# A change to a kernel

A Trainium2 kernel in raw Bass. Each change is traced through the code before it is run; then its result is given, and at the end why.

## The inputs

The reference program's inputs, by name, type and shape:

~~~text
L0_attn_x: float32 [2, 1024, 256]
L0_attn_Wq: float32 [2048, 256]
L0_attn_Wk: float32 [512, 256]
L0_attn_Wv: float32 [512, 256]
L0_attn_Wo: float32 [256, 2048]
L0_ffn_w_gate: float32 [256, 1024]
L0_ffn_w_up: float32 [256, 1024]
L0_ffn_w_down: float32 [1024, 256]
L0_c: float32 [2, 256]
L0_wmod: float32 [256, 1536]
L1_attn_Wk: float32 [256, 256]
L1_attn_Wv: float32 [256, 256]
L1_attn_Wo: float32 [256, 256]
L1_attn_ln_gamma: float32 [256]
L1_attn_ln_beta: float32 [256]
L1_ffn_gate_w: float32 [256, 8]
L1_ffn_w1: float32 [8, 256, 128]
L1_ffn_b1: float32 [8, 128]
L1_ffn_w2: float32 [8, 128, 256]
L1_ffn_b2: float32 [8, 256]
L1_ffn_shared_w1: float32 [256, 256]
L1_ffn_shared_b1: float32 [256]
L1_ffn_shared_w2: float32 [256, 256]
L1_ffn_shared_b2: float32 [256]
L1_c: float32 [2, 256]
L1_wmod: float32 [256, 1536]
~~~

## The kernel

This version passes the check below. Parts that the changes do not touch are left out, as marked.

~~~python
from contextlib import ExitStack
import numpy as np
import concourse.bass as bass
from concourse import mybir
F32 = mybir.dt.float32
F32R = mybir.dt.float32r
BF16 = mybir.dt.bfloat16
U32 = mybir.dt.uint32
ALU = mybir.AluOpType
ACT = mybir.ActivationFunctionType
AX = mybir.AxisListType
P = 128
B, S, D = 2, 1024, 256
KD = D // P
NC = S // P
# ... lines 16 to 20 left out
QKV = (H + 2 * KVH) * HD
DEN_EPS = 1e-6
VW = HD + 1
FI = 1024
# ... lines 25 to 27 left out
MB = 16
NMB = P // MB
INV_N = 2.0 / (MB * TD)
E, EH = 8, 128
GT = 4
NG = NT // GT
WCH = 512
# ... lines 35 to 37 left out
def nth(b, n):
    return n * B + (b + 1 - B)
# ... lines 40 to 42 left out
class Program:
# ... lines 44 to 47 left out
    def run(self):
        nc = self.nc
        def sb(name, shape, dt=F32):
            return self.keep.enter_context(nc.sbuf_tensor(name, shape, dt))
        self.x = sb("x_sb", [P, NT, D])
        self.ident = sb("ident", [P, P])
# ... lines 54 to 60 left out
        self.g_stats, self.g_mv = sb("g_stats", [P, GT, 6]), sb("g_mv", [P, GT, 2])
        self.g_veps, self.g_rstd = sb("g_veps", [P, GT]), sb("g_rstd", [P, GT])
        self.g_xn = sb("g_xn", [P, GT, D])
        self.w_in = [self.sem(f"w_in{i}") for i in range(QKV // WCH)]
# ... lines 65 to 75 left out
    def load_chunk(self, sp, n, src, width=WCH):
# ... lines 77 to 79 left out
    def chunk_high(self, engine, n, col, width=WCH):
        engine.wait_ge(self.w_in[n % len(self.w_in)], 16 * (n // len(self.w_in) + 1))
        if n:
            engine.wait_ge(self.w_half, n)
        dst = self.w_hi[:, :, col:col + width]
        if engine.engine == self.nc.scalar.engine:
            i = engine.activation(dst, self.raw(n, width), ACT.Copy)
        else:
            i = engine.tensor_copy(dst, self.raw(n, width))
        i.then_inc(self.w_half, 1)
    def chunk_low(self, dve, n, col, width=WCH):
        cols = slice(col, col + width)
        dve.wait_ge(self.w_half, n + 1)
        dve.tensor_tensor(self.w_lo[:, :, cols], self.raw(n, width), self.w_hi[:, :, cols].bitcast(F32), ALU.subtract
                          ).then_inc(self.w_ready, 1)
# ... lines 95 to 97 left out
    def modulation(self, l, wmod, scond, wide, sems, mod_ps, gate_ps, gmag, gneg):
        mod_t, gate_b, s = self.mod_t, self.gate_b, sems
# ... lines 100 to 122 left out
        def dve_gates(dve):
# ... lines 124 to 127 left out
            dve.scalar_tensor_tensor(gate_b[:, l].rearrange("p g b d -> p g (b d)"), gneg, -1.0, gmag,
                                     ALU.add, ALU.mult).then_inc(s["gate_done"], 1)
# ... lines 130 to 137 left out
    def group_norm(self, s):
        x, stats, mv, veps, rstd, xn = self.x, self.g_stats, self.g_mv, self.g_veps, self.g_rstd, self.g_xn
        def norms(dve, g):
            for i in range(GT):
                dve.bn_stats(stats[:, i, :], x[:, g * GT + i, :]).then_inc(s["stat_done"], 1)
            for i in range(GT):
                dve.wait_ge(s["stat_done"], g * GT + i + 1)
                dve.bn_aggr(mv[:, i, :], stats[:, i, :]).then_inc(s["aggr_done"], 1)
        def rstd_of(pool, g):
            pool.wait_ge(s["aggr_done"], GT * (g + 1))
            pool.tensor_tensor(veps[:], mv[:, :, 1], self.eps[:].broadcast_to([P, GT]), ALU.add).then_inc(s["veps_done"], 1)
            pool.wait_ge(s["veps_done"], g + 1)
            pool.tensor_tensor(rstd[:], veps[:], self.half[:].broadcast_to([P, GT]), ALU.pow).then_inc(s["rstd_done"], 1)
        def centre(dve, g):
            dve.wait_ge(s["rstd_done"], g + 1)
            if g:
                dve.wait_ge(s["turn_full"], KD * g)
            for i in range(GT):
                dve.tensor_scalar(xn[:, i, :], x[:, g * GT + i, :], mv[:, i, 0:1], rstd[:, i:i + 1],
                                  ALU.subtract, ALU.mult).then_inc(s["xn_done"], 1)
        return norms, rstd_of, centre
    def scan_norm_ops(self):
# ... lines 160 to 164 left out
        def x_aggregate(dve, b):
            dve.bn_aggr(mv[:, 0, b, :], stats[:, 0, b, :]).then_inc(s["x_aggr"], 1)
# ... lines 167 to 171 left out
        def x_centre(dve, c, b, n):
            dve.wait_ge(s["x_rstd"], nth(b, n))
            dve.tensor_scalar(xn[:, b], x[:, bass.ds(c + b * NC, 1), :].rearrange("p o d -> p (o d)"),
                              mv[:, 0, b, 0:1], rstd[:, 0, b:b + 1], ALU.subtract, ALU.mult).then_inc(s["xn_done"], 1)
# ... lines 176 to 178 left out
    def attention_phase(self):
        nc, a = self.nc, self.a
        x, ident, mod_t, gate_b, half, eps = self.x, self.ident, self.mod_t, self.gate_b, self.half, self.eps
        NW = QKV // WCH
        RI = 1 + KVH
        with ExitStack() as ctx:
            def sb(name, shape, dt=F32):
                return ctx.enter_context(nc.sbuf_tensor(name, shape, dt))
# ... lines 187 to 240 left out
            def _(sp):
# ... lines 242 to 265 left out
            def _(pool):
                pool.memset(ident[:], 0.0).then_inc(s["ident_zero"], 1)
# ... lines 268 to 277 left out
                def rstd_of(n, b):
                    pool.wait_ge(s["aggr_done"], n)
                    pool.tensor_tensor(veps[:, b:b + 1], mv[:, b, 1:2], eps[:], ALU.add).then_inc(s["veps_done"], 1)
                    pool.wait_ge(s["veps_done"], n)
                    pool.tensor_tensor(rstd[:, b:b + 1], veps[:, b:b + 1], half[:], ALU.pow).then_inc(s["rstd_done"], 1)
# ... lines 283 to 301 left out
            def _(act):
                def drain_turn(c, b, j, dst, src):
                    n = turn_item(c, b, j)
                    act.wait_ge(s["turn_full"], n + 1)
                    act.activation(dst, src, ACT.Copy).then_inc(s["turn_free"], 1)
# ... lines 307 to 352 left out
            def _(dve):
# ... lines 354 to 357 left out
                def norm(t, b):
                    dve.bn_stats(stats[:, b, :], x[:, t, :]).then_inc(s["stat_done"], 1)
                def aggregate(b):
                    dve.bn_aggr(mv[:, b, :], stats[:, b, :]).then_inc(s["aggr_done"], 1)
                def centre(t, n, b):
                    dve.wait_ge(s["rstd_done"], n)
                    dve.tensor_scalar(xn[:, b, :], x[:, t, :], mv[:, b, 0:1], rstd[:, b:b + 1],
                                      ALU.subtract, ALU.mult).then_inc(s["xn_done"], 1)
                def split(n, parity, drained):
                    dve.wait_ge(s["turn_free"], drained)
                    dve.tensor_copy(h_hi[:, parity], h[:, parity]).then_inc(s["hi_done"], 1)
                    dve.wait_ge(s["hi_done"], n)
                    dve.tensor_tensor(h_lo[:, parity], h[:, parity], h_hi[:, parity].bitcast(F32),
                                      ALU.subtract).then_inc(s["hl_done"], 1)
                def rope(item, parity, bank, c, n, first=False):
# ... lines 373 to 382 left out
                    dve.tensor_tensor(t2[:, parity].rearrange("p (g u d) -> p g u d", u=2, d=HD // 2),
                                      halves[:, :, ::-1, :], ss.broadcast_to([P, REP, 2, HD // 2]),
                                      ALU.mult).then_inc(s["proj_free"], 1)
# ... lines 386 to 399 left out
                dve.wait_ge(s["stat_done"], B)
# ... lines 401 to 426 left out
                def step(c, b, nxt, norm_on):
                    nb = 1 - b
                    nc_ = c + b
                    def masked(g):
                        dve.wait_ge(s["score_full"], at(c, b, KVH, g + 1))
                        dve.tensor_tensor(am[:, g % 2].rearrange("p (r t) -> p r t", r=REP),
                                          score[:, g % 2, :].rearrange("p (r t) -> p r t", r=REP),
                                          causal[:].unsqueeze(1).broadcast_to([P, REP, P]),
                                          ALU.mult).then_inc(s["score_free"], 1)
                    def normalise(g):
# ... lines 437 to 443 left out
                        dve.tensor_tensor(on[:, g % 2].rearrange("p (k h d) -> p k h d", k=2, h=2),
                                          pairs[:, :, :, 0:HD],
                                          rden[:].rearrange("p (k h) -> p k h", k=2).unsqueeze(3)
                                          .broadcast_to([P, 2, 2, HD]), ALU.mult).then_inc(s["num_free"], 1)
# ... lines 448 to 456 left out
                    if norm_on:
                        norm(bass.ds(c + (b * NC + 1), 1), b)
                        dve.wait_ge(s["stat_done"], at(c, b, 1, 3))
# ... lines 460 to 500 left out
                    if last(c, b):
                        dve.wait_ge(s["x_done"], NT - 1)
# ... lines 503 to 506 left out
                    dve.tensor_tensor(dx[:], proj[:, b, 0:D],
                                      gate_b[:, 0, 0, b, :], ALU.mult).then_inc(s["proj_free"], 1)
                    dve.wait_ge(s["proj_free"], 2 + n + 1)
                    xt = x[:, bass.ds(c + b * NC, 1), :].rearrange("p o d -> p (o d)")
                    dve.tensor_tensor(xt, xt, dx[:], ALU.add).then_inc(s["x_done"], 1)
# ... lines 512 to 515 left out
            def _(pe):
# ... lines 517 to 520 left out
                def norm_turn(n, parity, bank, norms):
                    pe.wait_ge(s["xn_done"], norms)
# ... lines 523 to 537 left out
                pe.wait_ge(s["hl_done"], 1)
# ... lines 539 to 548 left out
                def step(c, b, nxt, norm_on):
# ... lines 550 to 586 left out
                    if nxt:
                        pe.wait_ge(s["hl_done"], at(c, b, 1, 2))
# ... lines 589 to 622 left out
    def ffn_phase(self):
        nc, a = self.nc, self.a
        x, ident, mod_t, gate_b = self.x, self.ident, self.mod_t, self.gate_b
# ... lines 626 to 631 left out
        self.t_stats, self.t_mv, self.t_veps, self.t_rstd, self.t_xn, self.blocks, self.ident_n, self.rows_of = [
            self.keep.enter_context(nc.sbuf_tensor(n, shape, F32)) for n, shape in (
                ("t_stats", [P, 2, B, 6]), ("t_mv", [P, 2, B, 2]), ("t_veps", [P, 2, B]), ("t_rstd", [P, 2, B]),
                ("t_xn", [P, B, D]), ("head_blocks", [P, P]), ("ident_n", [P, P]), ("rows_of", [P, NMB]))]
        self.scan_s = {n: self.sem("t_" + n) for n in "x_stat x_aggr x_veps x_rstd xn_done const_step".split()}
        with ExitStack() as ctx:
            def sb(name, shape, dt=F32):
                return ctx.enter_context(nc.sbuf_tensor(name, shape, dt))
# ... lines 640 to 667 left out
            NCH = QKV // WCH + 2 * FI // WCH
# ... lines 669 to 672 left out
            def _(sp):
# ... lines 674 to 684 left out
            def _(pool):
                const_step = self.scan_s["const_step"]
                blocks, rows_of = self.blocks, self.rows_of
                rstd_of(pool, 1)
                pool.memset(blocks[:], INV_N).then_inc(const_step, 1)
# ... lines 690 to 702 left out
                def add_rows(g):
                    for i in range(GT):
                        n = g * GT + i
                        pool.wait_ge(s["dx_done"], n + 1)
                        pool.tensor_tensor(x[:, n, :], x[:, n, :], dx[:, n % 2], ALU.add).then_inc(s["x_done"], 1)
# ... lines 708 to 716 left out
            def _(act):
                def drain_norm(g):
                    b = g * GT // NC
                    for k in range(KD):
                        act.wait_ge(s["turn_full"], KD * g + k + 1)
                        if g:
                            act.wait_ge(s["hl_done"], g)
                        act.activation(h[:, k, :], turn[:, k, :], ACT.Identity,
                                       bias=mod_t[:, 0, SB_ * KD + k, b:b + 1],
                                       scale=mod_t[:, 0, CB * KD + k, b:b + 1]).then_inc(s["h_done"], 1)
# ... lines 727 to 747 left out
            def _(dve):
                def split(g):
                    dve.wait_ge(s["h_done"], KD * (g + 1))
                    dve.tensor_copy(h_hi[:, g % 2], h[:]).then_inc(s["hi_done"], 1)
                    dve.wait_ge(s["hi_done"], g + 1)
                    dve.tensor_tensor(h_lo[:, g % 2], h[:], h_hi[:, g % 2].bitcast(F32), ALU.subtract
                                      ).then_inc(s["hl_done"], 1)
# ... lines 755 to 788 left out
                def out_rows(g, i):
# ... lines 790 to 792 left out
                    if n >= 2:
                        dve.wait_ge(s["x_done"], n - 1)
                    dve.tensor_tensor(dx[:, n % 2], rows[:, n % 2, 0:D], gate_b[:, 0, 1, b, :], ALU.mult
# ... lines 796 to 800 left out
                for g in range(NG):
                    for m in range(NM):
# ... lines 803 to 807 left out
                        dve.tensor_tensor(hid[:, g % 2, m], up[:, n % 2, :], sg[:, n % 2], ALU.mult
# ... lines 809 to 814 left out
                        if g == 2 and m == 3:
                            self.split_chunk(dve, NCH, WKV)
# ... lines 817 to 830 left out
                dve.wait_ge(s["x_done"], NC + 1)
# ... lines 832 to 842 left out
            def _(pe):
                def norm_turn(g):
                    pe.wait_ge(s["xn_done"], GT * (g + 1))
                    for k in range(KD):
                        if g:
                            pe.wait_ge(s["h_done"], KD * (g - 1) + k + 1)
                        for i in range(GT):
                            t = pe.transpose(turn[:, k, i * P:(i + 1) * P], xn[:, i, k * P:(k + 1) * P], ident[:])
# ... lines 851 to 873 left out
                for g in range(NG):
                    pe.wait_ge(s["hl_done"], g + 1)
# ... lines 876 to 883 left out
                pe.wait_ge(s["h_done"], KD * NG)
# ... lines 885 to 894 left out
    def scan_phase(self):
        nc, a = self.nc, self.a
        x, ident, mod_t, gate_b, half, eps = self.x, self.ident, self.mod_t, self.gate_b, self.half, self.eps
        NH = E + 2
        self.moe_s = self.group_sems("m_", "const_made logit_full logit_kept top_step gate_step ratio_done gates_done "
                                     "gturn_full gturn_done hid_full act_done shared_full shared_kept expert_full "
                                     "acc_step dx_done x_done out_done")
        self.e_h, self.e_h_hi, self.e_h_lo = [
# ... lines 903 to 905 left out
        self.moe_small = [self.keep.enter_context(nc.sbuf_tensor(n, shape, F32)) for n, shape in (
            ("w2_sb", [P, NH, D]), ("b1_sb", [P, NH]), ("b2_sb", [P, D]), ("gate_w_sb", [P, KD, E]))]
        with ExitStack() as ctx:
            def sb(name, shape, dt=F32):
                return ctx.enter_context(nc.sbuf_tensor(name, shape, dt))
# ... lines 911 to 915 left out
            NCH = self.chunks
            blocks, ident_n = self.blocks, self.ident_n
            stats, mv, veps, rstd = self.t_stats, self.t_mv, self.t_veps, self.t_rstd
            U = B * KD
            UP = P // U
            xn, zn = self.t_xn, sb("t_zn", [P, B, D])
            h = sb("t_h", [P, B, KD, P])
            h_hi, h_lo = sb("t_h_hi", [P, B, KD, P], F32R), sb("t_h_lo", [P, B, KD, P], F32R)
            t1, t2 = sb("t_rope_cos", [P, B, D]), sb("t_rope_sin", [P, B, D])
# ... lines 925 to 931 stand in the diff
            dx = sb("t_dx", [P, B, D])
            kv_ps = ps("kv_ps", [P, B, 512])
            turn, z_ps = ps("t_turn", [P, 512]), ps("z_ps", [P, 512])
            g_ps = ps("g_ps", [P, U, 512])
            kv_dram = nc.dram_tensor("kv_scratch", (2, B, P, KD * 2 * P), F32, kind="Internal").ap()
            u_dram = nc.dram_tensor("u_scratch", (2, B, P, D), F32, kind="Internal").ap()
            def sems(name):
                return self.sem("t_" + name)
# ... lines 940 to 946 stand in the diff
            z_stat, z_aggr, z_rstd, zn_done = sems("z_stat"), sems("z_aggr"), sems("z_rstd"), sems("zn_done")
            zv_done = sems("z_veps")
            xn_turned, zn_turned, k_turned = sems("xn_turned"), sems("zn_turned"), sems("k_turned")
            h_done, hi_done, hl_done, o_done = sems("h_done"), sems("hi_done"), sems("hl_done"), sems("o_done")
            proj_full, rope_done, kr_done = sems("proj_full"), sems("rope_done"), sems("kr_done")
            rows_full, dx_done, x_done = sems("rows_full"), sems("dx_done"), sems("x_done")
            kv_out, kv_in, u_out, u_in = [[sems(f"{name}{b}") for b in range(B)] for name in ("kv_out", "kv_in", "u_out", "u_in")]
            block = ctx.enter_context(nc.Block())
            def tile(c, b):
                return bass.ds(c + b * NC, 1)
            def flat(ap):
                return ap.rearrange("p o d -> p (o d)")
            def unit(b, k, rows=MB):
                return slice(UP * (b * KD + k), UP * (b * KD + k) + rows)
            @block.sync
            def _(sp):
                def kv_rows(c, b):
# ... lines 964 to 966 left out
                    sp.dma_start(kv_dram[q, b], kv[:, q, b].rearrange("p k u e -> p (k u e)")).then_inc(kv_out[b], 16)
                    if c >= 2:
                        sp.wait_ge(g_full, 1 + (c - 1) * NMB)
                        sp.wait_ge(u_done, (c - 1) * NMB)
                    sp.wait_ge(kv_out[b], 16 * (c + 1))
                    for k in range(KD):
                        src = kv_dram[q, b].rearrange("(n s) (k d) -> k s n d", n=NMB, k=KD)[k]
                        sp.dma_start(kv_r[unit(b, k), q].rearrange("s n u e -> s n (u e)"), src).then_inc(kv_in[b], 16)
                def u_rows_out(c):
                    q = c % 2
                    sp.wait_ge(u_done, (c + 1) * NMB)
                    for b in range(B):
# ... lines 979 to 989 stand in the diff
                w2, b1, b2, gw = self.moe_small
                sp.dma_start(gw[:], a["gw"].rearrange("(k p) n -> p k n", p=P)).then_inc(self.moe_in, 16)
                sp.dma_start(b1[:], a["b1"]).then_inc(self.moe_in, 16)
                sp.wait_ge(zeroed, 3)
                sp.dma_start(b2[0:E + 1, :], a["b2"]).then_inc(self.moe_in, 16)
# ... lines 995 to 1000 stand in the diff
                    if c == 0:
                        sp.dma_start(w2[:], a["w2"].rearrange("(m p) n -> p m n", p=P)).then_inc(self.moe_in, 16)
                    if c in (1, 2, 3):
# ... lines 1004 to 1010 stand in the diff
                pool.memset(k_t[:, :, U * P:U * P + MB], 0.0).then_inc(zeroed, 1)
                def low(c, b):
# ... lines 1013 to 1023 stand in the diff
                    pool.wait_ge(zv_done, nth(b, c + 1))
                    pool.tensor_tensor(rstd[:, 1, b:b + 1], veps[:, 1, b:b + 1], half[:], ALU.pow).then_inc(z_rstd, 1)
                def add_rope(c, b):
                    pool.wait_ge(rope_done, nth(b, c + 1))
                    if c >= 2:
                        pool.wait_ge(k_turned, nth(b, c - 1))
                        pool.wait_ge(kv_out[b], 16 * (c - 1))
                    pool.tensor_tensor(kv[:, c % 2, b, :, 0], t1[:, b].rearrange("p (k e) -> p k e", k=KD),
                                       t2[:, b].rearrange("p (k e) -> p k e", k=KD), ALU.add).then_inc(kr_done, 1)
                def add_rows(c, b):
                    pool.wait_ge(dx_done, nth(b, c + 1))
                    xt = flat(x[:, tile(c, b), :])
                    pool.tensor_tensor(xt, xt, dx[:, b], ALU.add).then_inc(x_done, 1)
# ... lines 1037 to 1045 left out
                for c in range(NC):
                    prev, nxt, ahead = c > 0, c + 1 < NC, c + 2 < NC
# ... lines 1048 to 1050 left out
                    if nxt:
                        add_rope(c + 1, 0)
                    if prev:
                        for b in range(B):
# ... lines 1055 to 1074 stand in the diff
                    add_rows(NC - 2, b)
                for b in range(B):
                    z_rstd_of(NC - 1, b)
                for b in range(B):
                    add_rows(NC - 1, b)
            @block.scalar
            def _(act):
                def drain_norm(c, b):
                    act.wait_ge(xn_turned, nth(b, c + 1))
                    if c:
                        act.wait_ge(hl_done, nth(b, c))
# ... lines 1086 to 1088 left out
                    i.then_inc(h_done, 1)
                def high(c, b):
                    act.wait_ge(h_done, nth(b, c + 1))
                    if c:
                        act.wait_ge(proj_full, nth(b, c))
                    act.activation(h_hi[:, b], h[:, b], ACT.Copy).then_inc(hi_done, 1)
# ... lines 1095 to 1102 left out
                def keep_v(c, b):
                    act.wait_ge(rope_done, nth(b, c + 1))
                    if c >= 2:
                        act.wait_ge(z_kept, nth(b, c - 1))
                    act.activation(kv[:, c % 2, b, :, 1], kv_ps[:, b, D:2 * D].rearrange("p (k e) -> p k e", k=KD), ACT.Copy
                                   ).then_inc(v_kept, 1)
                def keep_k(c, b):
                    act.wait_ge(k_turned, nth(b, c + 1))
                    if c >= 2:
                        act.wait_ge(z_full, (c - 1) * NMB)
                    act.activation(k_t[:, c % 2, b * D:(b + 1) * D], kv_ps[:, b, 0:D], ACT.Copy).then_inc(kt_done, 1)
# ... lines 1114 to 1124 left out
                for c in range(NC):
                    nxt, ahead = c + 1 < NC, c + 2 < NC
# ... lines 1127 to 1129 left out
                    if nxt:
                        for b in range(B):
                            keep_v(c + 1, b)
                        for b in range(B):
                            keep_k(c + 1, b)
                    if ahead:
# ... lines 1136 to 1145 stand in the diff
            @block.vector
            def _(dve):
                def residual(c, n):
                    i = c * NMB + n
                    dve.wait_ge(z_full, i + 1)
                    if n == 0:
                        for b in range(B):
                            dve.wait_ge(kv_in[b], 16 * KD * (c + 1))
                            if c >= 2:
                                dve.wait_ge(u_out[b], 16 * KD * (c - 1))
                    dve.tensor_tensor(u_r[:, c % 2, n], kv_r[:, c % 2, n, 1], z_ps[:, 0:P], ALU.subtract).then_inc(u_done, 1)
                def new_w(i):
                    dve.wait_ge(g_full, i + 1)
                    dve.tensor_tensor(w[:], g_ps[:, :, 0:P], blocks[:].unsqueeze(1).broadcast_to([P, U, P]), ALU.mult
                                      ).then_inc(w_done, 1)
                def z_norm(c, b):
                    dve.wait_ge(z_kept, nth(b, c + 1))
                    dve.bn_stats(stats[:, 1, b, :], zs[:, b]).then_inc(z_stat, 1)
                def z_aggregate(c, b):
                    dve.wait_ge(z_stat, nth(b, c + 1))
                    dve.bn_aggr(mv[:, 1, b, :], stats[:, 1, b, :]).then_inc(z_aggr, 1)
                def z_centre(c, b):
# ... lines 1168 to 1170 left out
                    dve.tensor_scalar(zn[:, b], zs[:, b], mv[:, 1, b, 0:1], rstd[:, 1, b:b + 1],
                                      ALU.subtract, ALU.mult).then_inc(zn_done, 1)
                def out_rows(c, b):
                    dve.wait_ge(rows_full, nth(1, c + 1))
                    if c:
                        dve.wait_ge(x_done, nth(b, c))
                    dve.tensor_tensor(dx[:, b], turn[:, b * D:(b + 1) * D], gate_b[:, 1, 0, b, :], ALU.mult).then_inc(dx_done, 1)
                def rope_cos(c, b):
# ... lines 1179 to 1183 left out
                    dve.tensor_tensor(t1[:, b].rearrange("p (g d) -> p g d", d=hd),
                                      kv_ps[:, b, 0:D].rearrange("p (g d) -> p g d", d=hd), cc, ALU.mult)
                def rope_sin(c, b):
                    hd = TD // 2
                    ss = sin[:, bass.ds(c, 1), :].rearrange("p o (u d) -> p (o u) d", u=2).unsqueeze(1)
# ... lines 1189 to 1194 stand in the diff
                for b in range(B):
                    x_aggregate(dve, b)
                new_w(0)
                dve.wait_ge(xn_turned, nth(1, 1))
# ... lines 1199 to 1204 left out
                for c in range(NC):
                    prev, nxt, ahead = c > 0, c + 1 < NC, c + 2 < NC
                    def beside_g(n):
# ... lines 1208 to 1213 left out
                        if n == 2 and nxt:
                            rope_sin(c + 1, 0)
                        if n == 3 and nxt:
                            rope_cos(c + 1, 1)
                        if n == 4 and ahead:
                            x_centre(dve, c + 2, 1, c + 3)
                        if n == 5 and prev:
                            z_norm(c - 1, 1)
                        if n == 6 and c >= 2:
# ... lines 1223 to 1230 stand in the diff
                        if n == 1 and nxt:
                            rope_cos(c + 1, 0)
                        if n == 2 and ahead:
                            dve.wait_ge(xn_turned, nth(1, c + 2))
                            x_centre(dve, c + 2, 0, c + 3)
                        if n == 3 and nxt:
                            rope_sin(c + 1, 1)
                        if n == 4 and prev:
                            z_norm(c - 1, 0)
                        if n == 5:
                            if prev:
                                for b in range(B):
                                    z_aggregate(c - 1, b)
                            if c >= 2:
# ... lines 1245 to 1255 stand in the diff
                        if c * NMB + n + 1 < NC * NMB:
                            new_w(c * NMB + n + 1)
                        beside_z(n)
                for b in range(B):
# ... lines 1260 to 1269 left out
            def _(pe):
                def norm_turn(c):
                    for b in range(B):
                        pe.wait_ge(xn_done, nth(b, c + 1))
                        if c >= 1:
                            pe.wait_ge(kt_done, nth(b, c))
                        for k in range(KD):
                            t = pe.transpose(kv_ps[:, b, k * P:(k + 1) * P], xn[:, b, k * P:(k + 1) * P], ident[:])
                        t.then_inc(xn_turned, 1)
                def out_turn(c):
# ... lines 1280 to 1282 left out
                    for b in range(B):
                        for k in range(KD):
                            t = pe.transpose(turn[:, b * D + k * P:b * D + (k + 1) * P], zn[:, b, k * P:(k + 1) * P], ident[:])
                    t.then_inc(zn_turned, 1)
                def k_turn(c, b):
                    pe.wait_ge(kr_done, nth(b, c + 1))
                    pe.wait_ge(v_kept, nth(b, c + 1))
                    for k in range(KD):
                        t = pe.transpose(kv_ps[:, b, k * P:(k + 1) * P], kv[:, c % 2, b, k, 0], ident[:])
                    t.then_inc(k_turned, 1)
                def project(c, b, i):
                    hh, ww = [(h_hi, w_hi), (h_hi, w_lo), (h_lo, w_hi)][i]
                    if i == 0:
                        pe.wait_ge(hi_done, nth(b, c + 1))
                    if i == 2:
                        pe.wait_ge(hl_done, nth(b, c + 1))
# ... lines 1299 to 1309 left out
                def values(c, n):
                    pe.wait_ge(w_done, c * NMB + n + 1)
# ... lines 1312 to 1315 left out
                    for j in range(U):
                        col = j * P + n * MB
                        mm = pe.matmul(z_ps[UP * j:UP * (j + 1), 0:P], k_t[:, c % 2, col:col + UP], w[:, j],
                                       start=True, stop=True)
                    mm.then_inc(z_full, 1)
                def gradient(c, n):
                    pe.wait_ge(u_done, c * NMB + n + 1)
                    if n == 0:
                        for b in range(B):
                            pe.wait_ge(kv_in[b], 16 * KD * (c + 1))
                    for j in range(U):
                        rows = slice(UP * j, UP * j + MB)
                        mm = pe.matmul(g_ps[:, j, 0:P], kv_r[rows, c % 2, n, 0], u_r[rows, c % 2, n],
                                       start=False, stop=False, skip_group_check=True)
                    mm.then_inc(g_full, 1)
                for j in range(U):
                    mm = pe.matmul(g_ps[:, j, 0:P], ident[:], ident_n[:], start=True, stop=False, skip_group_check=True)
# ... lines 1333 to 1338 left out
                    k_turn(0, b)
                pe.wait_ge(self.small_in, 16 * 5)
                norm_turn(1)
                def keep_warm(times):
# ... lines 1343 to 1370 stand in the diff
                        if c * NMB + n + 1 < NC * NMB:
                            gradient(c, n)
                        beside_w(n)
                pe.wait_ge(u_done, NC * NMB)
# ... lines 1375 to 1382 left out
    def turn_group(self, pe, g, turn):
        s = self.moe_s
        pe.wait_ge(s["xn_done"], GT * (g + 1))
        for k in range(KD):
            if g:
                pe.wait_ge(s["h_done"], KD * (g - 1) + k + 1)
            for i in range(GT):
                t = pe.transpose(turn[:, k, i * P:(i + 1) * P], self.g_xn[:, i, k * P:(k + 1) * P], self.ident[:])
            t.then_inc(s["turn_full"], 1)
    def drain_group_norm(self, act, g, turn):
        s, b = self.moe_s, g * GT // NC
        for k in range(KD):
            act.wait_ge(s["turn_full"], KD * g + k + 1)
            if g:
                act.wait_ge(s["hl_done"], g)
                act.wait_ge(s["logit_full"], g)
            act.activation(self.e_h[:, k, :], turn[:, k, :], ACT.Identity,
                           bias=self.mod_t[:, 1, SB_ * KD + k, b:b + 1],
                           scale=self.mod_t[:, 1, CB * KD + k, b:b + 1]).then_inc(s["h_done"], 1)
    def split_group(self, dve, g):
        s, h_hi = self.moe_s, self.e_h_hi[:, g % 2]
        dve.wait_ge(s["h_done"], KD * (g + 1))
        dve.tensor_copy(h_hi, self.e_h[:]).then_inc(s["hi_done"], 1)
        dve.wait_ge(s["hi_done"], g + 1)
        dve.tensor_tensor(self.e_h_lo[:, g % 2], self.e_h[:], h_hi.bitcast(F32), ALU.subtract
                          ).then_inc(s["hl_done"], 1)
    def moe_phase(self):
        nc = self.nc
        x, ident, gate_b = self.x, self.ident, self.gate_b
        TOK = GT * P
        NH = E + 2
        out = self.out.rearrange("b (c p) d -> p (b c) d", p=P)
        with ExitStack() as ctx:
            def sb(name, shape, dt=F32):
                return ctx.enter_context(nc.sbuf_tensor(name, shape, dt))
# ... lines 1418 to 1421 left out
            h, h_hi, h_lo = self.e_h, self.e_h_hi, self.e_h_lo
            act_t = sb("m_act", [P, 2, NH, TOK])
# ... lines 1424 to 1439 left out
            s = self.moe_s
            norms, rstd_of, centre = self.group_norm(s)
            block = ctx.enter_context(nc.Block())
            @block.sync
            def _(sp):
                for n in range(NT):
                    sp.wait_ge(s["x_done"], n + 1)
# ... lines 1447 to 1449 left out
            def _(pool):
# ... lines 1451 to 1455 left out
                def add_row(g, i):
                    n = g * GT + i
                    pool.wait_ge(s["dx_done"], n + 1)
                    pool.tensor_tensor(x[:, n, :], x[:, n, :], dx[:, n % 2], ALU.add).then_inc(s["x_done"], 1)
# ... lines 1460 to 1470 left out
            def _(act):
                def gates_turned(g):
                    act.wait_ge(s["gturn_full"], g + 1)
                    act.activation(gates_t[:, g % 2], small[:].rearrange("p (i t) -> p i t", i=GT), ACT.Copy
                                   ).then_inc(s["gturn_done"], 1)
                def hidden(g, m):
                    n = g * NH + m
# ... lines 1478 to 1480 left out
                def keep_shared(n):
# ... lines 1482 to 1484 left out
                    act.activation(acc[:, n % 2], shared[:, 0:D], ACT.Copy).then_inc(s["shared_kept"], 1)
                act.wait_ge(self.moe_in, 16 * 4)
                for g in range(-1, NG):
                    for m in range(NH):
# ... lines 1489 to 1497 left out
            def _(dve):
                def gating(g):
# ... lines 1500 to 1510 left out
                    dve.tensor_tensor(diff[:], top[:, :, 1], top[:, :, 0], ALU.subtract).then_inc(s["top_step"], 1)
# ... lines 1512 to 1544 left out
                def gate_rows(g, i):
# ... lines 1546 to 1548 left out
                    if n >= 2:
                        dve.wait_ge(s["x_done"], n - 1)
                    dve.tensor_tensor(dx[:, n % 2], acc[:, n % 2], gate_b[:, 1, 1, b, :], ALU.mult).then_inc(s["dx_done"], 1)
# ... lines 1552 to 1570 left out
            def _(pe):
                def logits(g):
                    pe.wait_ge(s["h_done"], KD * (g + 1))
# ... lines 1574 to 1595 left out
                def shared_rows(g, i):
# ... lines 1597 to 1600 left out
                    pe.wait_ge(s["act_done"], (g + 1) * NH)
# ... lines 1602 to 1619 left out
                for g in range(-1, NG):
                    if g + 1 < NG:
                        pe.wait_ge(s["hl_done"], g + 2)
# ... lines 1623 to 1675 left out
~~~

## The check

Each version is built for the chip and then run in the instruction-level simulator with its race detector on. The run must end, and the outputs must be finite and agree with the reference within bounds. A version can fail by a data race, a semaphore race, a deadlock, NaN or inf, wrong values, a read of memory that it has not written, or a refusal by the build. The simulator fills memory that was never written with NaN and refuses most reads of bytes that still belong to an earlier tile.

## Change 1, to the kernel above

~~~diff
--- before.py
+++ after.py
@@ -925,7 +925,7 @@
             kv = sb("t_kv", [P, 2, B, KD, 2, P])
             k_t = sb("k_turned", [P, 2, U * P + MB])
             kv_r, u_r = sb("kv_rows", [P, 2, NMB, 2, P]), sb("u_rows", [P, 2, NMB, P])
-            u_tok = sb("t_u", [P, B, D])
+            u_tok = sb("t_u", [P, 2, B, D])
             w = sb("t_w", [P, U, P])
             zs = sb("t_z", [P, B, D])
             o_t = sb("t_o", [P, B, KD, P])
@@ -940,7 +940,8 @@
             self.stage_for(ctx, "t_stage", NCH, 3)
             x_norm, x_aggregate, x_rstd_of, x_centre = self.scan_norm_ops()
             x_stat, xn_done = self.scan_s["x_stat"], self.scan_s["xn_done"]
-            e_norms, e_rstd, e_centre = self.group_norm(self.moe_s)
+            e_s = self.moe_s
+            _, e_rstd, _ = self.group_norm(e_s)
             zeroed = sems("zeroed")
             z_full, u_done, g_full, w_done = sems("z_full"), sems("u_done"), sems("g_full"), sems("w_done")
             z_kept, v_kept, kt_done = sems("z_kept"), sems("v_kept"), sems("kt_done")
@@ -979,11 +980,19 @@
                         for k in range(KD):
                             dst = u_dram[q, b].rearrange("(n s) (k d) -> k s n d", n=NMB, k=KD)[k]
                             sp.dma_start(dst, u_r[unit(b, k), q]).then_inc(u_out[b], 16)
+                def u_rows_back(c):
                     for b in range(B):
-                        if c:
-                            sp.wait_ge(z_kept, nth(b, c))
+                        if c >= 2:
+                            sp.wait_ge(z_kept, nth(b, c - 1))
                         sp.wait_ge(u_out[b], 16 * KD * (c + 1))
-                        sp.dma_start(u_tok[:, b], u_dram[q, b]).then_inc(u_in[b], 16)
+                        sp.dma_start(u_tok[:, c % 2, b], u_dram[c % 2, b]).then_inc(u_in[b], 16)
+                def last_rows(n):
+                    c = NC - 1
+                    sp.wait_ge(u_done, c * NMB + n + 1)
+                    for b in range(B):
+                        for k in range(KD):
+                            sp.dma_start(u_tok[n * MB:(n + 1) * MB, c % 2, b, k * P:(k + 1) * P], u_r[unit(b, k), c % 2, n]
+                                         ).then_inc(u_in[b], 16)
                 sp.wait_ge(zeroed, 1)
                 for b in range(B):
                     kv_rows(0, b)
@@ -995,6 +1004,8 @@
                 for c in range(NC):
                     if c:
                         u_rows_out(c - 1)
+                        if c + 1 < NC:
+                            u_rows_back(c - 1)
                     if c + 1 < NC:
                         for b in range(B):
                             kv_rows(c + 1, b)
@@ -1004,7 +1015,11 @@
                         i = c - 1
                         wide = min(WCH, NH * P - i * WCH)
                         self.load_chunk(sp, NCH + i, a["w1"][:, i * WCH:i * WCH + wide], wide)
-                u_rows_out(NC - 1)
+                sp.wait_ge(z_kept, nth(1, NC - 2))
+                for n in range(NMB):
+                    last_rows(n)
+                    if n == 1:
+                        u_rows_back(NC - 2)
             @block.gpsimd
             def _(pool):
                 pool.memset(kv_r[:], 0.0).then_inc(zeroed, 1)
@@ -1013,11 +1028,11 @@
                     pool.wait_ge(hi_done, nth(b, c + 1))
                     pool.tensor_tensor(h_lo[:, b], h[:, b], h_hi[:, b].bitcast(F32), ALU.subtract).then_inc(hl_done, 1)
                 def keep_z(c, b):
-                    pool.wait_ge(u_in[b], 16 * (c + 1))
+                    pool.wait_ge(u_in[b], 16 * (c + 1) if c + 1 < NC else 16 * (c + KD * NMB))
                     if c:
                         pool.wait_ge(zn_done, nth(b, c))
                     pool.tensor_tensor(zs[:, b].rearrange("p (k e) -> p k e", k=KD), kv[:, c % 2, b, :, 1],
-                                       u_tok[:, b].rearrange("p (k e) -> p k e", k=KD), ALU.subtract).then_inc(z_kept, 1)
+                                       u_tok[:, c % 2, b].rearrange("p (k e) -> p k e", k=KD), ALU.subtract).then_inc(z_kept, 1)
                 def z_rstd_of(c, b):
                     pool.wait_ge(z_aggr, nth(b, c + 1))
                     pool.tensor_tensor(veps[:, 1, b:b + 1], mv[:, 1, b, 1:2], eps[:], ALU.add).then_inc(zv_done, 1)
@@ -1055,20 +1070,24 @@
                             keep_z(c - 1, b)
                     if nxt:
                         add_rope(c + 1, 1)
-                    if not nxt:
-                        e_rstd(pool, 0)
                     if prev:
                         for b in range(B):
                             z_rstd_of(c - 1, b)
+                    if c == NC - 2:
+                        e_rstd(pool, 0)
                     if c >= 2:
                         for b in range(B):
                             add_rows(c - 2, b)
                     if ahead:
                         for b in range(B):
                             low(c + 2, b)
+                    if c in (4, 5, 6):
+                        i = c - 4
+                        self.chunk_low(pool, NCH + i, i * WCH, min(WCH, NH * P - i * WCH))
                     if not nxt:
-                        for i in range(3):
-                            self.chunk_low(pool, NCH + i, i * WCH, min(WCH, NH * P - i * WCH))
+                        pool.wait_ge(e_s["hi_done"], 1)
+                        pool.tensor_tensor(self.e_h_lo[:, 0], self.e_h[:], self.e_h_hi[:, 0].bitcast(F32), ALU.subtract
+                                           ).then_inc(e_s["hl_done"], 1)
                 for b in range(B):
                     keep_z(NC - 1, b)
                 for b in range(B):
@@ -1136,10 +1155,13 @@
                         for b in range(B):
                             drain_norm(c + 2, b)
                             high(c + 2, b)
+                    if c in (4, 5, 6):
+                        i = c - 4
+                        self.chunk_high(act, NCH + i, i * WCH, min(WCH, NH * P - i * WCH))
                     if not nxt:
-                        for i in range(3):
-                            self.chunk_high(act, NCH + i, i * WCH, min(WCH, NH * P - i * WCH))
                         self.drain_group_norm(act, 0, kv_ps)
+                        act.wait_ge(e_s["h_done"], KD)
+                        act.activation(self.e_h_hi[:, 0], self.e_h[:], ACT.Copy).then_inc(e_s["hi_done"], 1)
                 for c in (NC - 2, NC - 1):
                     for b in range(B):
                         drain_out(c, b)
@@ -1189,6 +1211,16 @@
                     dve.tensor_tensor(t2[:, b].rearrange("p (g u d) -> p g u d", u=2, d=hd),
                                       kv_ps[:, b, 0:D].rearrange("p (g u d) -> p g u d", u=2, d=hd)[:, :, ::-1, :],
                                       ss.broadcast_to([P, TH, 2, hd]), ALU.mult).then_inc(rope_done, 1)
+                def e_norm(i):
+                    dve.wait_ge(x_done, nth(0, i + 1))
+                    dve.bn_stats(self.g_stats[:, i, :], x[:, i, :]).then_inc(e_s["stat_done"], 1)
+                def e_aggregate(i):
+                    dve.wait_ge(e_s["stat_done"], i + 1)
+                    dve.bn_aggr(self.g_mv[:, i, :], self.g_stats[:, i, :]).then_inc(e_s["aggr_done"], 1)
+                def e_centre(i):
+                    dve.wait_ge(e_s["rstd_done"], 1)
+                    dve.tensor_scalar(self.g_xn[:, i, :], x[:, i, :], self.g_mv[:, i, 0:1], self.g_rstd[:, i:i + 1],
+                                      ALU.subtract, ALU.mult).then_inc(e_s["xn_done"], 1)
                 for b in range(B):
                     x_norm(dve, 1, b)
                 dve.wait_ge(x_stat, nth(1, 2))
@@ -1223,8 +1255,13 @@
                             out_rows(c - 2, 1)
                         if n == 7 and prev:
                             z_centre(c - 1, 1)
-                        if not nxt and n == 3:
-                            e_centre(dve, 0)
+                        if c == NC - 2 and n < 2:
+                            e_norm(2 * n)
+                        if c == NC - 2 and n == 4:
+                            for i in range(GT):
+                                e_aggregate(i)
+                        if not nxt and n < 2:
+                            e_centre(2 * n)
                     def beside_z(n):
                         if n == 0 and ahead:
                             x_norm(dve, c + 2, 1)
@@ -1245,11 +1282,10 @@
                                 out_rows(c - 2, 0)
                         if n == 6 and prev:
                             z_centre(c - 1, 0)
-                        if not nxt and n == 0:
-                            dve.wait_ge(x_done, nth(1, GT))
-                            e_norms(dve, 0)
-                        if not nxt and n == 6:
-                            self.split_group(dve, 0)
+                        if c == NC - 2 and n in (0, 2):
+                            e_norm(n + 1)
+                        if not nxt and n < 2:
+                            e_centre(2 * n + 1)
                     for n in range(NMB):
                         residual(c, n)
                         beside_g(n)
@@ -1343,28 +1379,43 @@
                     for _ in range(times):
                         pe.matmul(z_ps[:], ident[:], wo[:].rearrange("p k d -> p (k d)"), start=True, stop=True)
                 keep_warm(4)
+                def idle_u(times):
+                    for _ in range(times):
+                        pe.matmul(g_ps[:, 3, P:2 * P], ident[:], blocks[:], start=False, stop=False, skip_group_check=True)
+                def idle_w(times):
+                    for _ in range(times):
+                        pe.matmul(z_ps[:, P:2 * P], ident[:], blocks[:], start=True, stop=True)
                 for c in range(NC):
                     prev, nxt, ahead = c > 0, c + 1 < NC, c + 2 < NC
                     def beside_u(n):
-                        if n in (0, 1, 2) and nxt:
+                        long = n < 3 and nxt or n in (3, 4) and c >= 2
+                        if n < 3 and nxt:
                             project(c + 1, n // 2, (0, 2, 1)[n])
                         if n in (3, 4) and c >= 2:
                             out_rows(c - 2, n - 3, 0)
                         if n == 5 and nxt:
                             k_turn(c + 1, 0)
-                        if n == 5 and not nxt:
+                        if n == 2 and not nxt:
                             self.turn_group(pe, 0, kv_ps)
                         if n == 7 and ahead:
                             norm_turn(c + 2)
+                        elif not long:
+                            idle_u(1)
                     def beside_w(n):
-                        if n in (0, 1, 2) and nxt:
+                        if n < 3 and nxt:
                             project(c + 1, (n + 1) // 2, (1, 0, 2)[n])
-                        if n in (3, 4) and c >= 2:
+                            idle_w(1)
+                        elif n in (3, 4) and c >= 2:
                             out_rows(c - 2, n - 3, 1)
-                        if n == 5 and nxt:
+                            idle_w(1)
+                        elif n == 5 and nxt:
                             k_turn(c + 1, 1)
-                        if n == 7 and prev:
+                            idle_w(2)
+                        elif n == 7 and prev:
                             out_turn(c - 1)
+                            idle_w(1)
+                        else:
+                            idle_w(3)
                     for n in range(NMB):
                         values(c, n)
                         beside_u(n)
~~~

### Trace

1. The hunks in order.
 - `u_tok` gains two slots, [P, 2, B, D], 2 KiB per partition more.
 - `e_s` replaces the three unpacked helpers; only `e_rstd` is kept.
 - sync: `u_rows_back(c)` splits off the DRAM-to-`u_tok` load. `last_rows(n)` copies `u_r` to `u_tok` directly. Both increment `u_in[b]`.
 - sync loop: `u_rows_back(c - 1)` runs for c = 1..6, then there is a tail of 8 `last_rows` with `u_rows_back(NC - 2)` after n = 1.
 - pool: `keep_z` gets new counts and the slot `c % 2`. `e_rstd` moves to c = 6, `chunk_low` to c = 4, 5, 6, and the low half of `e_h` moves here.
 - scalar: `chunk_high` moves to c = 4, 5, 6, and the high half of `e_h` moves here.
 - vector: `e_norm`, `e_aggregate` and `e_centre` are spread over c = 6 and 7.
 - tensor: `idle_u` writes `g_ps[:, 3, P:2P]`, `idle_w` writes `z_ps[:, P:2P]`, and `turn_group` moves to n = 2.

2. Early normalisation. `e_norm(i)` waits `x_done` at `nth(0, i + 1)`, which is 1, 3, 5, 7 for i = 0..3. `add_rows` adds b = 0 then b = 1, so 7 means chunk 3 of b = 0 is written. Pool does that in its c = 5 trip, and the tiles read are `x[:, 0..3]`. Bn_stats 0 to 3 are issued in order, and the aggregates wait 1..4. `e_rstd` waits `aggr_done` 4, which Vector reaches at c = 6, n = 4. The Pool work before it, `z_rstd_of(5)`, needs `z_aggr` from n = 5 of the same Vector trip. No Vector wait before that depends on the later `add_rows(4)`: `out_rows(4, b)` asks only for chunk 3. No cycle shows.

3. Centre, turn and split for group 0. At c = 7 the order is `e_centre(0)`, (1), (2), (3), over by `beside_z(1)`. `turn_group` in `beside_u(2)` waits `xn_done` 4 and follows `values(7, 2)`. Its destination `kv_ps` was last read by `keep_k(7, b)`; the waits of `values` on the k_t copies are among the omitted lines. ScalarE then waits `h_done` 2 before the Copy, and Pool waits `hi_done` 1 before the subtraction. Each operand is SBUF for Pool, so the operands are legal.

4. Weight chunks at c = 4, 5, 6. They write `w_hi` and `w_lo` columns 0 to 1279 while `project` still reads the kv weights at an offset `WKV` whose value is not printed. The ffn phase splits the kv weights at g = 2 while its own weights are still in use, which points to separate columns. The loads come at c = 1, 2, 3, and `chunk_low` waits `w_half` n + 1. The printed lines give no fault.

5. Does `idle_u` collide with a Vector read in bank 3 of `g_ps`? The reader is `new_w`. `values(c, n)` waits `w_done` c·8+n+1, so that read has ended before `beside_u(n)`, and the next one needs the `g_full` of the gradient issued after it. `start=False` leaves the running sums' written bits alone. The idle columns only add ident times `blocks`, which is finite.

6. Does `idle_w` collide with `residual` in `z_ps`? For all but the last item, `gradient` has waited `u_done` for that item, so the reader is finished. At c = 7, n = 7 no gradient is issued, but `out_turn(6)` precedes `idle_w(1)` and transposes `zn`. `z_centre(6, 1)` stands in `beside_g(7)`, after `residual(7, 7)` on Vector. The exact wait of `out_turn` is omitted; the transpose depends on that centring.

7. Now `u_in[b]`, run by hand. The in-loop `u_rows_back(0..5)` adds 6 × 16 = 96. `keep_z(0..5)` asks 16, 32, ..., 96, each before the next slot reuse: `u_rows_back(c)` waits `z_kept` at `nth(b, c - 1)`, the reader of slot c % 2 two chunks back. These match.

8. The tail. Sync waits `z_kept >= nth(1, 6)` = 12, so `keep_z(5, 1)` is over and `u_in[b]` is exactly 96. `last_rows(0)` waits `u_done` 57 and issues k = 0 and k = 1 for each b: 112, then 128. `last_rows(1)` brings 144 and 160. Only then does `u_rows_back(6)` bring 176. The remaining six calls add 192, giving 368.

9. The consumers. `keep_z(7, b)` asks 16 * (7 + 2 * 8) = 368, which is the full total and correct. `keep_z(6, b)` has c + 1 = 7 < 8, so it asks 16 * 7 = 112. Is 112 the arrival of chunk 6? No: the first 16 above 96 come from `last_rows(0)`, a copy into slot 1, while chunk 6 belongs in slot 0 and is issued four copies later on the same semaphore.

10. Does something else hold Pool back? In Pool's c = 7 trip, `add_rope` is skipped and `keep_z(6, b)` is reached with only this wait and `zn_done` at `nth(b, 6)`, already due from chunk 5. Neither follows the load of chunk 6. Nor can `u_rows_back(6)` be earlier: sync issues it after waiting `u_done` 58. Its own waits, `z_kept` at `nth(b, 6)` and `u_out[b]` 224, do not include the reader.

11. How the wait is met. The two copies k = 0 and k = 1 of `last_rows(0)` are in flight together on `u_in[b]`, with nothing between them. The Trainium skill's DMA page warns that completion is not FIFO and that two DMAs sharing one semaphore can fill a count by a mix of engine completions. So 112 can be met by k = 0, by k = 1 or by parts of both, and on a slow Pool by later ones. The wait is ambiguous on every schedule. Behind it, Pool reads `u_tok[:, 0, b]` while the load of chunk 6 is unordered with that read, a data race as well; the bytes there would be chunk 4's.

12. Forecast. The `keep_z(6, b)` wait at 112 is certain to be met by increments of other copies in flight. The wait comes before the read that would race, so the semaphore race is expected first, with the data race on `u_tok` slot 0 as the close alternative. The other places show no fault in the printed lines.

Verdict before the run: it fails with a semaphore race (chance of passing: 4 in 100).

### Result

The version failed with a semaphore race.

~~~text
SemaphoreRace: Pool (I-7356) waits for semaphore $247 t_u_in0 >= 112, which can be met by SP (I-7049) (incremented it to 112) and also by SP (I-7050) (incremented it to 128): on hardware the wait may pass after either.
~~~

## Trying a fix

Step 9 found it: `keep_z(6, 0)` waits for `t_u_in0` >= 112, while I-7049 and I-7050, the two copies of `last_rows(0)`, bring 112 and 128. Chunk 6 must bring 112, and must land before any `last_rows` copy is issued; moving its load alone leaves them overlapping.

~~~diff
--- before.py
+++ after.py
@@ -1017,8 +1017,9 @@
                         self.load_chunk(sp, NCH + i, a["w1"][:, i * WCH:i * WCH + wide], wide)
                 sp.wait_ge(z_kept, nth(1, NC - 2))
+                u_rows_back(NC - 2)
+                for b in range(B):
+                    sp.wait_ge(u_in[b], 16 * (NC - 1))
                 for n in range(NMB):
                     last_rows(n)
-                    if n == 1:
-                        u_rows_back(NC - 2)
             @block.gpsimd
             def _(pool):
~~~

Chunk 6 raises each `u_in[b]` from 96 to 112, and the new wait orders every `last_rows` increment after those counted by `keep_z(6, b)`. Sixteen copies then reach 368, as `keep_z(7, b)` asks. The load needs only `z_kept` and `u_out[b]`, which earlier work supplies, so no cycle appears. No semaphore or memory is added. The remaining risk is a second fault in the moved weight chunks or idle matmuls, parts of which rest on left-out lines. Chance of passing: 86 in 100.

The patched version passed the check.

The patched version passes, though it was not run on a chip. The fault is cured, but with more order than the data needs: both `u_tok[:, 0, b]` loads must land before `last_rows(0)` writes slot 1, so the overlap of the chunk 6 load with those copies is given up, and with it the load's place after n = 1. A semaphore of their own for the `last_rows` copies, on which `keep_z(7, b)` would wait as well, could leave that overlap in place; it would take more semaphores. The moved weight chunks and idle matmuls were tested only together with everything else.

## Why change 1 failed

The message shows what went wrong: either of two increments in flight together could take the count past the wait. An increment that could meet a wait in place of one that it counts must be ordered after that wait, or after the increments that it counts; the second copy of `last_rows(0)` was ordered after neither. Before the change `u_in[b]` received one load per chunk, and sync waited for `z_kept` at `nth(b, c)`, the reader of the previous load, before it issued the next.

A chip would be harmed too (not run): the code lets Pool read `u_tok[:, 0, b]` before chunk 6 is loaded.

The trace in hindsight. Step 9 decided it, with the counts of steps 7 and 8, which hold. Step 10 is false in one detail: "`z_kept` at `nth(b, 6)`". The code has `nth(b, c - 1)`, so for c = 6 it is `nth(b, 5)`, 9 or 10. The conclusion there stands, since neither value covers the reader.

The data race of step 11 was not reported: the run stopped at the semaphore race. In the patched version Pool's wait can be met only once chunk 6 has landed. Steps 3, 4 and 6 rested on left-out lines, namely the waits of `values`, the value of `WKV` and the wait of `out_turn`. The patched version leaves those places unchanged, so the check accepts them.

To carry over. When new DMA copies are made to increment a semaphore that already counts one load per chunk, list its increments in issue order and check that every existing count, not just the final total, still stands for the load its reader needs. Issue order alone is not enough: check also that each increment which a wait does not count is ordered after that wait, or after the increments that it counts.
